# A change to a kernel

A Trainium2 kernel in raw Bass. Each change is traced through the code before it is run; then its result is given, and at the end why.

## The inputs

The reference program's inputs, by name, type and shape:

~~~text
x: float32 [32, 32, 256]
ctx_1024: float32 [32, 257, 256]
mask_BxSxS_ik0: int32 [32, 32, 32]
mask_BxS2_if0: int32 [32, 257]
L0_xattn_Wq1: float32 [256, 512]
L0_xattn_Wk1: float32 [256, 512]
L0_xattn_Wv1: float32 [256, 512]
L0_xattn_Wk2: float32 [256, 512]
L0_xattn_Wv2: float32 [256, 512]
L0_xattn_Wo: float32 [512, 256]
L0_xattn_bo: float32 [256]
L0_attn_Wq: float32 [256, 256]
L0_attn_bq: float32 [256]
L0_attn_Wk: float32 [256, 256]
L0_attn_bk: float32 [256]
L0_attn_Wv: float32 [256, 256]
L0_attn_bv: float32 [256]
L0_attn_Wg: float32 [256, 256]
L0_attn_bg: float32 [256]
L0_attn_gamma: float32 [16]
L0_ffn_gate_w: float32 [8, 256]
L0_ffn_gate_b: float32 [8]
L0_ffn_w1: float32 [8, 256, 1024]
L0_ffn_b1: float32 [8, 1024]
L0_ffn_w2: float32 [8, 1024, 256]
L0_ffn_b2: float32 [8, 256]
L0_ffn_sw1: float32 [256, 1024]
L0_ffn_sb1: float32 [1024]
L0_ffn_sw2: float32 [1024, 256]
L0_ffn_sb2: float32 [256]
L1_xattn_sa_w: float32 [6, 4, 256, 256]
L1_xattn_sa_b: float32 [6, 4, 256]
L1_xattn_ca_w: float32 [6, 4, 256, 256]
L1_xattn_ca_b: float32 [6, 4, 256]
L1_xattn_ln_g: float32 [6, 3, 256]
L1_xattn_ln_b: float32 [6, 3, 256]
L1_xattn_w1: float32 [6, 256, 1024]
L1_xattn_b1: float32 [6, 1024]
L1_xattn_w2: float32 [6, 1024, 256]
L1_xattn_b2: float32 [6, 256]
L1_attn_Wqkv: float32 [256, 768]
L1_attn_Wo: float32 [256, 256]
L1_attn_bo: float32 [256]
L1_ffn_g1: float32 [256]
L1_ffn_be1: float32 [256]
L1_ffn_mix_w: float32 [256, 256]
L1_ffn_mix_b: float32 [256]
L1_ffn_g2: float32 [256]
L1_ffn_be2: float32 [256]
L1_ffn_router_w: float32 [256, 8]
L1_ffn_w1: float32 [8, 256, 1024]
L1_ffn_b1: float32 [8, 1024]
L1_ffn_w2: float32 [8, 1024, 256]
L1_ffn_b2: float32 [8, 256]
L2_xattn_Wk: float32 [256, 256]
L2_xattn_bk: float32 [256]
L2_xattn_Wv: float32 [256, 256]
L2_xattn_bv: float32 [256]
L2_xattn_Wq: float32 [256, 256]
L2_xattn_bq: float32 [256]
L2_xattn_Woff: float32 [80, 256]
L2_xattn_boff: float32 [80]
L2_xattn_Wo: float32 [256, 256]
L2_xattn_bo: float32 [256]
L2_attn_proj_mat: float32 [16, 128]
L2_attn_Wq: float32 [256, 256]
L2_attn_bq: float32 [256]
L2_attn_Wk: float32 [256, 256]
L2_attn_bk: float32 [256]
L2_attn_Wv: float32 [256, 256]
L2_attn_bv: float32 [256]
L2_attn_Wo: float32 [256, 256]
L2_attn_bo: float32 [256]
L2_ffn_w_gate: int32 [768, 256]
L2_ffn_w_up: int32 [768, 256]
L2_ffn_w_down: int32 [256, 768]
L3_xattn_Wq: float32 [256, 256]
L3_xattn_bq: float32 [256]
L3_xattn_Wkv: float32 [512, 256]
L3_xattn_bkv: float32 [512]
L3_xattn_q_gamma: float32 [16]
L3_xattn_q_beta: float32 [16]
L3_xattn_k_gamma: float32 [16]
L3_xattn_k_beta: float32 [16]
L3_xattn_Wproj: float32 [256, 256]
L3_xattn_bproj: float32 [256]
L3_attn_a_logit: float32 [256]
L3_attn_W_dx: float32 [272, 256]
L3_attn_b_dx: float32 [256]
L3_attn_W_x: float32 [272, 256]
L3_attn_b_x: float32 [256]
L3_attn_W_gx: float32 [256, 256]
L3_attn_b_gx: float32 [256]
L3_attn_W_ga: float32 [256, 256]
L3_attn_b_ga: float32 [256]
L3_attn_W_o: float32 [256, 256]
L3_attn_b_o: float32 [256]
L3_ffn_Wq: float32 [256, 256]
L3_ffn_bq: float32 [256]
L3_ffn_Wk: float32 [256, 256]
L3_ffn_bk: float32 [256]
L3_ffn_Wv: float32 [256, 256]
L3_ffn_bv: float32 [256]
L3_ffn_Wp: float32 [256, 256]
L3_ffn_bp: float32 [256]
L3_ffn_Wr: float32 [15, 256]
L3_ffn_br: float32 [15]
L3_ffn_Ws: float32 [2, 256]
L3_ffn_bs: float32 [2]
L3_ffn_temperature: float32 [16, 1, 1]
L3_ffn_query_embedding: float32 [16, 1, 16]
~~~

## The kernel

This version passes the check below. Parts that the changes do not touch are left out, as marked.

~~~python
from contextlib import ExitStack
import numpy as np
import concourse.bass as bass
from concourse import mybir
F32 = mybir.dt.float32
I32 = mybir.dt.int32
ALU = mybir.AluOpType
ACT = mybir.ActivationFunctionType
AX = mybir.AxisListType
P = 128
NB = 32
LQ = 32
LK = 257
D = 256
DC = D // P
GB = P // LQ
# ... lines 17 to 102 left out
WA, WB, WC = 6144, 4096, 2048
# ... lines 104 to 120 left out
    def link(ins, behind=0):
        count[0] += 1
        ins.then_inc(sem, 1)
        if count[0] > behind:
            eng.wait_ge(sem, count[0] - behind)
# ... lines 126 to 128 left out
def layer_norm(eng, link, v, s, n, out, x, stats):
    link(v.bn_stats(stats[:, 0:6], x))
    v.bn_aggr(stats[:, 6:8], stats[:, 0:6]).then_inc(s["var_ready"], 1)
    eng.wait_ge(s["power_ready"], n + 1)
    return v.tensor_scalar(out, x, stats[:, 6:7], stats[:, 8:9], ALU.subtract, ALU.mult)
def power(E, pool, s, n, out, x, add, exponent="minus_half"):
    pool.wait_ge(s["var_ready"], n + 1)
    E.nc.gpsimd.tensor_scalar(out, x, add, None, ALU.add).then_inc(s["added_eps"], 1)
    pool.wait_ge(s["added_eps"], n + 1)
# ... lines 138 to 140 left out
    E.nc.gpsimd.tensor_tensor(out, out, e, ALU.pow).then_inc(s["power_ready"], 1)
# ... lines 142 to 145 left out
    E.nc.all_engine_barrier(sem_only=True)
def send_for(E, name, pairs):
    if name not in E.loads:
        E.loads[name] = (E.st.enter_context(E.nc.semaphore(f"{name}_weights")), len(pairs))
# ... lines 150 to 164 left out
def joint_attention(E, tag, wq, wkT, wv, wo, own_w, rows, ctx_rows, value_weights, send_later):
    nc, ps = E.nc, E.ps
    dh = 64
    M = 8 * dh // P
# ... lines 169 to 171 left out
    KW = LK - 1
# ... lines 173 to 186 left out
    jobs = [j for it in sorted(order) for part in order[it] for j in part]
    number = {(k, a): i for i, (k, a, _) in enumerate(jobs)}
    evacuated = [sum(j[2] == e for j in jobs[:i + 1]) for i, (_, _, e) in enumerate(jobs)]
    with ExitStack() as st:
# ... lines 191 to 195 left out
        qT, KT = sb("qT", [P, 2, M, P]), sb("KT", [P, 2, GB, M, LQ])
# ... lines 197 to 203 left out
        def wait_evacuated(eng, n):
            eng.wait_ge(s["evac_" + jobs[n][2]], evacuated[n])
        def live(K):
            return REST + dh * (K % 2), dh * (1 - K % 2)
        with nc.Block(no_gpsimd_drain=True) as block:
            @block.sync
            def _(sp):
                def load(g):
                    sp.dma_start(E.ctx[:, g % 2], E.ctx_dram[g]).then_inc(s[f"ctx{g % 2}"], 16)
                for K in range(T):
                    if K >= 3:
                        sp.wait_ge(s["job_done"], number["PC", K - 3] + 1)
# ... lines 216 to 228 left out
                sp.wait_ge(s["ctx0"], 16 * (NG // 2 - 1))
                sp.wait_ge(s["rel_stored"], 16 * NG)
            @block.tensor
            def _(pe):
# ... lines 233 to 238 left out
                def job(kind, arg):
# ... lines 240 to 272 left out
                    last.then_inc(s["job_done"], 1)
                def wide_queries(g, c):
# ... lines 275 to 279 left out
                    for i in range(M):
                        for t in range(2):
                            half = slice(dh * t, dh * (t + 1))
                            last = mm(bank(n + t)[:, i * P:(i + 1) * P], wkT[half, i, c * P:(c + 1) * P], qT[half, g % 2, i], start=True, stop=True)
                            if i == M - 1:
                                last.then_inc(s["job_done"], 1)
# ... lines 286 to 354 left out
            def _(dve):
                v = nc.vector
                link = chain(dve, s["dve_step"])
                def normalise(g):
                    if g:
                        dve.wait_ge(s["job_done"], number["n", g - 1] + 1)
                    layer_norm(dve, link, v, s, g, n_sb[:], E.x[:, g], stats).then_inc(s["n_ready"], 1)
                def take(kind, arg):
                    n = number[kind, arg]
                    dve.wait_ge(s["job_done"], n + 1)
# ... lines 365 to 447 left out
            def _(act):
                a = nc.scalar.activation
                def take(kind, arg):
                    n = number[kind, arg]
                    act.wait_ge(s["job_done"], n + 1)
                    o = bank(n)
                    if kind == "n":
                        if arg:
                            act.wait_ge(s["job_done"], number["rest", 2 * arg - 1] + 1)
                        last = nc.scalar.copy(nT[:].rearrange("p c t -> p (c t)"), o[:, 0:D])
                    elif kind == "k1":
                        if arg >= 2:
                            act.wait_ge(s["scores_done"], GB * (arg - 1))
                        last = nc.scalar.copy(KT[:, arg % 2], o.rearrange("p (m j q) -> p j m q", m=M, j=GB))
# ... lines 462 to 464 left out
                    last.then_inc(s["evac_act"], 1)
                def exponentials(K):
# ... lines 467 to 473 left out
                    for t in range(2):
                        a(probs[:, K % 2, t, dh:dh + KS], ps[:, SCORE + t, 0:KS], ACT.Exp, bias=negmax[:, K % 2, t:t + 1], accum_out=sums[:, K % 3, t:t + 1]).then_inc(s["exp_done"], 1)
# ... lines 476 to 480 left out
                def copy_turned(K):
                    g, j = K // GB, K % GB
                    act.wait_ge(s["turned"], K + 1)
                    if j == 0 and g >= 2:
                        act.wait_ge(s["job_done"], number["y", g - 2] + 1)
# ... lines 486 to 493 left out
                            if e == "act":
                                take(kind, arg)
                    if 0 <= it - 2 < T:
                        copy_turned(it - 2)
        end_round(nc, handles)
def context_attention(E, tag, wq, wk, wv, wo, rows, bq, bk, norm, last_v):
    nc, ps = E.nc, E.ps
    U = DC * GB
# ... lines 502 to 514 stand in the diff
    jobs, at, by_unit = [], {}, {}
    for it in its:
        placed = []
        if 0 <= it - 2 < UNITS:
            placed.append((it - 2, "T", None, "act"))
        if it >= U and it % U == 3:
            placed.append((it // U - 1, "Y", None, "dve"))
        if it // U + 1 < NG:
            placed += [(it // U + 1, *job) for job in prep[it % U]]
        if it % 2 and 0 <= it - 3 < UNITS:
            placed.append(((it - 3) // 2, "PV", None, "dve"))
        by_unit[it] = [(len(jobs) + i, *job) for i, job in enumerate(placed)]
        for job in placed:
            at[job[:3]] = len(jobs)
            jobs.append(job)
    evacuated = []
    seen = {"dve": 0, "act": 0}
    for job in jobs:
        seen[job[3]] += 1
# ... lines 534 to 541 stand in the diff
        qblk = sb("qblk", [P, 2, DC, GB, 2 * LQ])
        KT, V = sb("KT", [P, 2, DC, GB * KW]), sb("V", [P, 2, GB, KC, D])
        probs, pT = sb("probs", [P, 2, 2, 4, KW]), sb("pT", [P, 4, 2, KC, P])
        negmax, totals, last_e, rates = (sb(n, [P, 2, 2, 4]) for n in ("negmax", "totals", "last_e", "rates"))
        blend, attnT, ytmp = sb("blend", [P, 2, LQ]), sb("attnT", [P, DC, P]), sb("ytmp", [P, D])
        qsq, qrs = sb("qsq", [P, D]), sb("qrs", [P, D])
        sq, rstd = sb("sq", [P, 2, DC, 2 * KW]), sb("rstd", [P, DC, 2 * KW])
        last_b, last_k, last_r, less_last = sb("last_b", [P, DC, NB]), sb("last_k", [P, DC, NB]), sb("last_r", [P, DC, NB]), sb("less_last", [P, DC, NB])
        def need_evacuated(eng, tile, kind, arg=None):
            name, n = evacuated[at[tile, kind, arg]]
            eng.wait_ge(s[name], n)
        def need_job(eng, tile, kind, arg=None):
            eng.wait_ge(s["job_done"], at[tile, kind, arg] + 1)
# ... lines 555 to 557 left out
        with nc.Block(no_gpsimd_drain=True) as blk:
            @blk.sync
            def _(sp):
                for tile in range(1, NG):
                    if tile >= 2:
                        need_job(sp, tile - 2, "V", GB - 1)
                    sp.dma_start(E.ctx[:, tile % 2, :, 0:GB * KW], E.ctx_rel[tile]).then_inc(s[f"ctx{tile % 2}"], 16)
                sp.wait_ge(s["ctx0"], 16 * (NG // 2 - 1))
                sp.wait_ge(s["ctx1"], 16 * (NG // 2))
            @blk.tensor
            def _(pe):
                mm, tr = nc.tensor.matmul, nc.tensor.transpose
                def job(n, tile, kind, arg, e):
                    o = ps[:, RING + n % RB]
                    if n >= RB:
                        pe.wait_ge(s[evacuated[n - RB][0]], evacuated[n - RB][1])
                    if kind == "T":
                        last = transposes(o, tile)
                    elif kind == "PV":
                        last = values(o, 2 * tile)
                    elif kind == "n":
                        pe.wait_ge(s["n_ready"], tile + 1)
                        for c in range(DC):
                            last = tr(o[:, c * P:(c + 1) * P], n_sb[:, c * P:(c + 1) * P], E.c("ident"))
                    elif kind == "q":
                        need_evacuated(pe, tile, "n")
                        for m in range(DC):
                            for c in range(DC):
                                last = mm(o[:, m * P:(m + 1) * P], wq[:, c, m * P:(m + 1) * P], nT[:, c], start=c == 0, stop=c == DC - 1)
                    elif kind == "qvar":
                        need_evacuated(pe, tile, "q")
                        last = mm(o[:, 0:D], E.c("head_ones"), qsq[:], start=True, stop=True)
                    elif kind == "K":
# ... lines 591 to 593 left out
                        for c in range(DC):
                            last = mm(o, wk[:, c, m * P:(m + 1) * P], E.ctx[:, tile % 2, c, 2 * i * KW:2 * (i + 1) * KW], start=c == 0, stop=c == DC - 1)
                    elif kind == "kvar":
                        m, i = arg
                        pe.wait_ge(s["norm_sq"], (tile * 2 + i) * DC + m + 1)
                        last = mm(o, E.c("head_ones"), sq[:, i, m], start=True, stop=True)
                    elif kind == "V":
                        for b in range(KC):
                            first = arg * KW + b * P
                            for c in range(DC):
                                last = mm(o[:, b * D:(b + 1) * D], E.ctx[:, tile % 2, c, first:first + P], wv[:, c], start=c == 0, stop=c == DC - 1)
                    elif kind == "Y":
                        need_evacuated(pe, (tile + 1) * U // 2 - 1, "PV")
                        for c in range(DC):
                            last = mm(o[:, 0:D], attnT[:, c], wo[:, c], start=c == 0, stop=c == DC - 1)
                    last.then_inc(s["job_done"], 1)
                def last_keys():
                    for m in range(DC):
                        for c in range(DC):
                            last = mm(ps[:, LAST, m * NB:(m + 1) * NB], wk[:, c, m * P:(m + 1) * P], E.last[:, c], start=c == 0, stop=c == DC - 1)
                    last.then_inc(s["last_raw"], 1)
                def last_norms():
                    pe.wait_ge(s["last_sq"], 3 * DC)
                    mm(ps[:, LAST, D:D + DC * NB], E.c("head_ones"), last_r[:].rearrange("p m b -> p (m b)"), start=True, stop=True).then_inc(s["last_raw"], 1)
                def scores(K):
                    tile, cc, j = K // U, K % U // GB, K % GB
# ... lines 620 to 626 stand in the diff
                        rows = slice(32 * r, 32 * (r + 1))
                        for a in range(2):
                            last = mm(ps[64 * a:64 * (a + 1), r, 0:KW], qblk[rows, tile % 2, cc, j + a], KT[rows, tile % 2, cc, (j + a) * KW:(j + a + 1) * KW], start=True, stop=True)
                    last.then_inc(s["scores_done"], 1)
                def transposes(o, K):
                    half, j = K // GB, K % GB
                    pe.wait_ge(s["scaled"], K + 1)
                    for i in range(2):
# ... lines 635 to 637 left out
                def values(o, K):
                    tile, cc, j = K // U, K % U // GB, K % GB
                    need_evacuated(pe, K + 1, "T")
                    if K % U == 0:
                        need_evacuated(pe, tile, "V", GB - 1)
                    for a in range(2):
                        for c in range(KC):
                            for r in range(4):
                                last = mm(o[32 * r:32 * (r + 1), a * 64:(a + 1) * 64], V[:, tile % 2, j + a, c, cc * P + 32 * r:cc * P + 32 * (r + 1)],
# ... lines 647 to 657 left out
            def _(dve):
                v = nc.vector
                link = chain(dve, s["dve_step"])
                def normalise(tile):
                    layer_norm(dve, link, v, s, tile, n_sb[:], E.x[:, tile], stats).then_inc(s["n_ready"], 1)
                def block_diagonal(q, par):
                    for m in range(DC):
                        last = v.tensor_tensor(
                            qblk[:, par, m].rearrange("p j (h q) -> p j h q", h=2), q[:, m].rearrange("p (j q) -> p j q", j=GB).unsqueeze(2).to_broadcast([P, GB, 2, LQ]),
                            E.c("qmask32").unsqueeze(1).unsqueeze(3).to_broadcast([P, GB, 2, LQ]), ALU.mult)
                    return last
                def take(n, tile, kind, arg, e):
                    if kind == "kvar":
                        if arg[0] == 0:
# ... lines 672 to 677 stand in the diff
                    dve.wait_ge(s["job_done"], n + 1)
                    q2 = qT[:].rearrange("p m t -> p (m t)")
                    if kind == "PV":
                        own_heads(o, 2 * tile)
                        return
                    if kind == "q":
                        for m in range(DC):
# ... lines 685 to 695 stand in the diff
                        last = v.tensor_copy(V[:, tile % 2, arg], o.rearrange("p (b d) -> p b d", b=KC))
                    elif kind == "Y":
                        v.tensor_tensor(ytmp[:], o[:, 0:D], rows["bo"], ALU.add).then_inc(s["evac_dve"], 1)
                        need_evacuated(dve, tile, "Y")
                        v.tensor_tensor(E.x[:, tile], ytmp[:], E.x[:, tile], ALU.add).then_inc(s["stored"], 1)
                        return
                    last.then_inc(s["evac_dve"], 1)
                unscaled = []
# ... lines 704 to 709 stand in the diff
                        link(last)
                        for m in range(DC):
                            for j in (2 * i, 2 * i + 1):
                                seq = tile * GB + j
                                last = v.tensor_scalar(KT[:, tile % 2, m, j * KW:(j + 1) * KW], KT[:, tile % 2, m, j * KW:(j + 1) * KW], less_last[:, m, seq:seq + 1], None, ALU.add)
                        last.then_inc(s["keys_ready"], 1)
                    unscaled.clear()
                def last_shift():
                    dve.wait_ge(s["last_rate"], 1)
                    link(v.scalar_tensor_tensor(last_k[:], last_k[:], norm[2], last_r[:], ALU.mult, ALU.mult))
                    link(v.tensor_scalar(last_k[:], last_k[:], norm[3], None, ALU.add))
                    link(v.tensor_scalar(less_last[:], last_k[:], -1.0, norm[3], ALU.mult, ALU.add))
                def maxima(K):
# ... lines 723 to 725 left out
                    link(v.tensor_reduce(peak, ps[:, 0:4, 0:KW], AX.X, ALU.max, negate=True))
                    v.tensor_scalar(peak, peak, 0.0, None, ALU.min).then_inc(s["max_ready"], 1)
                def pair_rates(K):
                    half, j = K // GB, K % GB
                    dve.wait_ge(s["exp_done"], 2 * K + 4)
                    dve.wait_ge(s["last_exp"], K // 2 + 1)
# ... lines 732 to 734 left out
                def own_heads(o, K):
                    tile, cc, j = K // U, K % U // GB, K % GB
                    if K % U == 0 and tile:
                        need_job(dve, tile - 1, "Y")
                    if K:
                        need_evacuated(dve, K // 2 - 1, "PV")
                    both = o[:, 0:P].rearrange("p (j h q) -> p j h q", j=2, h=2)
                    seq = tile * GB + j
                    last_share = last_v[:, cc, seq:seq + 2].unsqueeze(2).to_broadcast([P, 2, LQ])
# ... lines 744 to 747 left out
                for it in its:
# ... lines 749 to 755 left out
                    if it == 3 - U:
                        last_shift()
# ... lines 758 to 765 left out
                dve.wait_ge(s["stored"], NG)
            @blk.gpsimd
            def _(pool):
                def scale(K):
                    pool.wait_ge(s["rates_ready"], K // 2 + 1)
                    half, j = K // GB, K % GB
                    at = slice(2 * (j % 2), 2 * (j % 2) + 2)
                    nc.gpsimd.tensor_tensor(probs[:, half % 2, j // 2, at], probs[:, half % 2, j // 2, at], rates[:, half % 2, j // 2, at].unsqueeze(2).to_broadcast([P, 2, KW]), ALU.mult).then_inc(s["scaled"], 1)
                power(E, pool, s, 0, stats[:, 8:9], stats[:, 7:8], 1e-5)
                for it in its:
                    if 0 <= it - 1 < UNITS and it % 2:
                        scale(it - 1)
                        scale(it)
                    if it % U == U - 1 and it // U + 2 < NG:
                        power(E, pool, s, it // U + 2, stats[:, 8:9], stats[:, 7:8], 1e-5)
            @blk.scalar
            def _(act):
                a = nc.scalar.activation
                def take(n, tile, kind, arg, e):
                    o = ps[:, RING + n % RB]
# ... lines 786 to 795 stand in the diff
                        need(act, "keys_ready", tile * 2 + i)
                        a(rstd[:, m], o, ACT.Ln, scale=1.0 / 16, bias=E.c("eps5")).then_inc(s["evac_act"], 1)
# ... lines 798 to 803 stand in the diff
                    act.wait_ge(s["job_done"], n + 1)
                    if kind == "T":
                        if tile >= 4:
                            need_job(act, tile // 2 - 2, "PV")
# ... lines 808 to 826 stand in the diff
                    for m in range(DC):
                        raw = ps[:, LAST, m * NB:(m + 1) * NB]
                        a(last_b[:, m], raw, ACT.Identity, bias=bk[:, m:m + 1]).then_inc(s["last_sq"], 1)
                        a(last_r[:, m], raw, ACT.Square, bias=bk[:, m:m + 1]).then_inc(s["last_sq"], 1)
                        a(last_k[:, m], raw, ACT.Identity, bias=bk[:, m:m + 1]).then_inc(s["last_sq"], 1)
                def last_rates():
                    act.wait_ge(s["last_raw"], 2)
                    a(last_r[:].rearrange("p m b -> p (m b)"), ps[:, LAST, D:D + DC * NB], ACT.Ln, scale=1.0 / 16, bias=E.c("eps5")).then_inc(s["last_log"], 1)
                    act.wait_ge(s["last_log"], 1)
                    a(last_r[:], last_r[:], ACT.Exp, scale=-0.5).then_inc(s["last_rate"], 1)
                def exponentials(K):
                    j, half = K % GB, K // GB
                    act.wait_ge(s["max_ready"], K // 2 + 1)
                    if K >= U:
                        need_job(act, K + 1 - U, "T")
                    for r in range(4):
                        a(probs[:, half % 2, j // 2, r], ps[:, r, 0:KW], ACT.Exp, bias=negmax[:, half % 2, j // 2, r:r + 1], accum_out=totals[:, half % 2, j // 2, r:r + 1]).then_inc(s["exp_done"], 1)
                    a(last_e[:, half % 2, j // 2], negmax[:, half % 2, j // 2], ACT.Exp).then_inc(s["last_exp"], 1)
# ... lines 845 to 858 left out
def self_attention(E, tag, w, bq=None, bk=None, rope=None, unit_norm=False, query_scale=None, decay=None, bv_row=None, gate_row=None,
                   bv_cols=None, bo=None, heads_gate=None):
    nc, ps = E.nc, E.ps
    SC, VAL, RING, RB = 0, 2, 6, 2
# ... lines 863 to 866 left out
    engine_of = {"n": "act", "qk": "act", "v": "dve" if bv_row is not None else "act",
                 "rot": "dve", "gate": "dve", "norm": "act"}
    kinds = ["qk", "n", "v"] + (["rot"] if rope else []) + (["gate"] if gated else []) + (["norm"] if norms else [])
    jobs = [("n", 0)]
    for step in range(NG):
        jobs += [(k, step + (k == "n")) for k in kinds if k != "n" or step + 1 < NG]
    number = {j: i for i, j in enumerate(jobs)}
    evacuated = []
    seen = {"dve": 0, "act": 0}
    for kind, _ in jobs:
        seen[engine_of[kind]] += 1
        evacuated.append(("evac_" + engine_of[kind], seen[engine_of[kind]]))
    with ExitStack() as st:
        s, handles = signals(st, nc, tag, "n_ready job_done evac_dve evac_act rotated squared logs rstd_ready qblk_ready scores_done shifted exp_done pT_ready "
                             "pv_done attn_ready cosine_ready turned attnT_ready y_ready y_taken gate_in gate_ready scored gate_exp v_stored v_spread0 v_spread1 dve_step var_ready added_eps power_ready")
# ... lines 882 to 887 left out
        V, qblk = sb("V", [3, GB, D]), sb("qblk", [2, DC, GB, 2 * LQ])
# ... lines 889 to 899 left out
        def wait_job(eng, kind, tile):
            eng.wait_ge(s["job_done"], number[kind, tile] + 1)
# ... lines 902 to 905 left out
        with nc.Block(no_gpsimd_drain=True) as block:
            @block.tensor
            def _(pe):
                mm, tr = nc.tensor.matmul, nc.tensor.transpose
                def job(kind, g):
                    n = number[kind, g]
                    o = bank(n)
                    if n >= RB:
                        pe.wait_ge(s[evacuated[n - RB][0]], evacuated[n - RB][1])
# ... lines 915 to 936 left out
                    last.then_inc(s["job_done"], 1)
                def scores(g):
                    pe.wait_ge(s["qblk_ready"], g + 1)
# ... lines 940 to 998 left out
            def _(dve):
                v = nc.vector
                link = chain(dve, s["dve_step"])
                def statistics(g):
                    link(v.bn_stats(stats[:, g, 0:6], E.x[:, g]))
                    v.bn_aggr(stats[:, g, 6:8], stats[:, g, 0:6]).then_inc(s["var_ready"], 1)
                def normalise(g):
                    dve.wait_ge(s["power_ready"], g + 1)
# ... lines 1007 to 1045 left out
                def square(g):
                    q2 = qk[:, g % 2].rearrange("p a b -> p (a b)")[:, 0:norm_cols]
                    if not rope:
                        wait_evacuated(dve, "qk", g)
                    v.tensor_tensor(tmp[:, 0:norm_cols], q2, q2, ALU.mult).then_inc(s["squared"], 1)
                def scale(g):
                    q2 = qk[:, g % 2].rearrange("p a b -> p (a b)")[:, 0:norm_cols]
                    dve.wait_ge(s["rstd_ready"], g + 1)
                    if unit_norm:
                        own = qk[:, g % 2, 2:4].rearrange("p a b -> p (a b)")
# ... lines 1056 to 1060 left out
                        last.then_inc(s["qblk_ready"], 1)
# ... lines 1062 to 1066 left out
                def two_heads(g):
# ... lines 1068 to 1070 left out
                    last.then_inc(s["qblk_ready"], 1)
# ... lines 1072 to 1149 left out
            def _(sp):
                for g in range(NG):
# ... lines 1152 to 1156 left out
                    for b in range(4):
                        sp.dma_start(V[LQ * b:LQ * (b + 1), g % 3], E.value_rows[g].rearrange("(j p) d -> p j d", j=GB)).then_inc(s[f"v_spread{g % 2}"], 16)
# ... lines 1159 to 1170 left out
            def _(act):
                a = nc.scalar.activation
                def take(kind, g):
# ... lines 1174 to 1192 left out
                    elif kind == "norm":
                        if g:
                            act.wait_ge(s["qblk_ready"], g)
                        a(rstd[:, 0:norm_cols], o[:, 0:norm_cols], ACT.Ln, bias=E.c("eps6" if unit_norm else "zero")).then_inc(s["evac_act"], 1)
                        wait_evacuated(act, "norm", g)
                        a(rstd[:, 0:norm_cols], rstd[:, 0:norm_cols], ACT.Exp, scale=-0.5).then_inc(s["rstd_ready"], 1)
                        return
                    last.then_inc(s["evac_act"], 1)
# ... lines 1201 to 1249 left out
def feature_major(E, tag, nT):
    nc, ps = E.nc, E.ps
    HALVES = [range(0, NG // 2), range(NG // 2, NG)]
    with ExitStack() as st:
# ... lines 1254 to 1256 left out
        with nc.Block(no_gpsimd_drain=True) as block:
# ... lines 1258 to 1274 left out
            def _(dve):
                v = nc.vector
                link = chain(dve, s["dve_step"])
                for tiles in HALVES:
# ... lines 1279 to 1283 left out
                    last.then_inc(s["var_ready"], 1)
                for i, tiles in enumerate(HALVES):
                    dve.wait_ge(s["power_ready"], i + 1)
# ... lines 1287 to 1289 left out
def mlp_block(E, s, bufs, nT, steps, chunks, func, glu=False, loads=(), norm=None):
# ... lines 1291 to 1295 left out
    with nc.Block(no_gpsimd_drain=True) as block:
# ... lines 1297 to 1337 left out
        def _(act):
            for i, step in enumerate(steps):
                if i >= 2:
                    act.wait_ge(s["down_done"], (i - 1) * TH)
                for m in range(chunks):
# ... lines 1343 to 1348 left out
                    else:
                        nc.scalar.activation(hid[:, i % 2, m], ps[:, n % 4], func, bias=step["b1"](m)).then_inc(s["hid_ready"], 1)
# ... lines 1351 to 1357 left out
        def _(dve):
            v = nc.vector
            link = chain(dve, s["dve_step"])
            def add(i):
# ... lines 1362 to 1370 left out
                if norm:
# ... lines 1372 to 1382 left out
                    last.then_inc(s["var_ready"], 1)
                    dve.wait_ge(s["power_ready"], i + 1)
# ... lines 1385 to 1404 left out
def expert_layer(E, tag, w12, b1, func, gating, pre=None, shared=None, behind=None, behind_all=None, norm_to=None):
# ... lines 1406 to 1419 left out
    gw, gb, kind, comb, b2 = gating
    HALVES = [range(0, NG // 2), range(NG // 2, NG)]
    TURNS, MIXED, LOGITS, RANKS, COMB, Y = ([0, 1] if pre else [0, 1, 2, 3]), [2, 3, 6, 7], 4, 5, 4, 6
# ... lines 1423 to 1428 left out
    WB = len(weights)
    EARLY = WB - 1 if T else WB
    with ExitStack() as st:
# ... lines 1432 to 1438 left out
        sc, eq, one1, one2, both, t8, where = (sb(n, [NG, NE]) for n in ("sc", "eq", "one1", "one2", "both", "t8", "where"))
# ... lines 1440 to 1450 left out
        with nc.Block(no_gpsimd_drain=True) as block:
# ... lines 1452 to 1625 left out
            def _(pool):
                made = 0
                def norm(tiles):
# ... lines 1629 to 1653 left out
            def _(act):
# ... lines 1655 to 1664 left out
                for n in range(N):
                    if n >= 2:
                        act.wait_ge(s["down_done"], n - 1)
                    for h in range(2):
                        act.wait_ge(s["up_done"], 2 * n + h + 1)
                        for i in range(4):
                            m = 4 * h + i
                            bias = E.cols[:, shared_b1 + m:shared_b1 + m + 1] if block_of(n) is None else b1_sb[:, block_of(n) % WB, m:m + 1]
# ... lines 1673 to 1677 left out
            def _(dve):
# ... lines 1679 to 1681 left out
                def statistics(x, tiles):
# ... lines 1683 to 1687 left out
                    last.then_inc(s["var_ready"], 1)
                def await_power():
                    powers[0] += 1
                    dve.wait_ge(s["power_ready"], powers[0])
# ... lines 1692 to 1812 left out
                def gathered_sum(g):
# ... lines 1814 to 1816 left out
                    if norm_to is not None:
                        link(v.bn_stats(stats[:, g, 0:6], E.x[:, g]))
                        last = v.bn_aggr(stats[:, g, 6:8], stats[:, g, 0:6])
                        if g >= NG - 2:
                            last.then_inc(s["var_ready"], 1)
# ... lines 1822 to 1865 left out
def decoder_layers(E, A):
    nc, ps = E.nc, E.ps
    KC = 2
    VC = GB * KC
    KW = KC * P
    U = DC * GB
    RING, RB = 4, 4
# ... lines 1873 to 1896 left out
    with ExitStack() as st:
# ... lines 1898 to 1902 left out
        nT, qT, qblk = sb("nT", [DC, P]), sb("qT", [DC, P]), sb("qblk", [2, DC, GB, 2 * LQ])
        KT, V = sb("KT", [2, DC, GB * KW]), sb("V", [2, VC, D])
# ... lines 1905 to 1925 left out
        jobs, at = [], {}
# ... lines 1927 to 1953 left out
        def need_evacuated(eng, pos, kind, arg=None):
            name, n = evacuated[at[pos, kind, arg]]
            eng.wait_ge(s[name], n)
        def need_job(eng, pos, kind, arg=None):
            eng.wait_ge(s["job_done"], at[pos, kind, arg] + 1)
# ... lines 1959 to 1963 left out
        with nc.Block(no_gpsimd_drain=True) as blk:
            @blk.sync
            def _(sp):
# ... lines 1967 to 1969 left out
                for step in range(N):
                    if step < NPOS:
                        if step >= 2:
                            need_job(sp, step - 2, "V", GB - 1)
                        sp.dma_start(E.ctx[:, step % 2, :, 0:GB * KW], E.ctx_rel[step % NG]).then_inc(s[f"ctx{step % 2}"], 16)
# ... lines 1975 to 2000 left out
            def _(pe):
                mm, tr = nc.tensor.matmul, nc.tensor.transpose
                def job(n, step, u, kind, arg, engine):
                    o = ps[:, RING + n % RB]
                    if n >= RB:
                        pe.wait_ge(s[evacuated[n - RB][0]], evacuated[n - RB][1])
                    if kind in ("T", "PV"):
                        (transposes if kind == "T" else values)(o, *ca_unit(arg)).then_inc(s["job_done"], 1)
# ... lines 2009 to 2081 left out
                    last.then_inc(s["job_done"], 1)
                def scores(k, pos, cc, j):
                    tile = pos % NG
                    if k % U == 0:
                        pe.wait_ge(s["qblk_ready"], pos + 1)
# ... lines 2087 to 2115 left out
            def _(dve):
# ... lines 2117 to 2119 left out
                def norm_statistics(o, kind, n, tile):
# ... lines 2121 to 2125 left out
                    v.bn_aggr(stats[kind][:, 6:8], stats[kind][:, 0:6]).then_inc(s["var_ready"], 1)
                    norms[0] += 1
                    return norms[0]
                def norm_apply(kind, count, tile):
                    y = ytmp[kind][:]
                    dve.wait_ge(s["power_ready"], count)
# ... lines 2132 to 2135 left out
                def take(n, step, u, kind, arg, engine):
# ... lines 2137 to 2139 left out
                    dve.wait_ge(s["job_done"], n + 1)
# ... lines 2141 to 2166 left out
                    else:
                        norm = {"Y": "ca", "S7": "sa", "D3": "dm"}[kind]
# ... lines 2169 to 2176 left out
                def pair_rates(k, pos, cc, j):
                    dve.wait_ge(s["exp_done"], 2 * k + 4)
                    dve.wait_ge(s["last_exp"], k // 2 + 1)
# ... lines 2180 to 2182 left out
                def own_heads(o, n, k, pos, cc, j):
# ... lines 2184 to 2187 left out
                    seq = GB * tile + j
# ... lines 2189 to 2191 left out
                def own_queries(pos):
# ... lines 2193 to 2197 left out
                    last.then_inc(s["qblk_ready"], 1)
# ... lines 2199 to 2241 left out
            def _(pool):
# ... lines 2243 to 2246 left out
                def scale(k, pos, cc, j):
                    pool.wait_ge(s["rates_ready"], k // 2 + 1)
                    at = slice(2 * (j % 2), 2 * (j % 2) + 2)
                    nc.gpsimd.tensor_tensor(probs[:, cc, j // 2, at], probs[:, cc, j // 2, at], rates[:, cc, j // 2, at].unsqueeze(2).to_broadcast([P, 2, KW]), ALU.mult).then_inc(s["scaled"], 1)
# ... lines 2251 to 2262 left out
            def _(act):
                a = nc.scalar.activation
                def take(n, step, u, kind, arg, engine):
# ... lines 2266 to 2268 left out
                    act.wait_ge(s["job_done"], n + 1)
                    if kind == "T":
# ... lines 2271 to 2273 left out
                        nc.scalar.copy(pT[:, k % 4].rearrange("p t c x -> p (t c x)"), o).then_inc(s["evac_act"], 1)
# ... lines 2275 to 2302 left out
                    last.then_inc(s["evac_act"], 1)
                def exponentials(k, pos, cc, j):
# ... lines 2305 to 2307 left out
                    for r in range(4):
                        a(probs[:, cc, j // 2, r], ps[:, r, 0:KW], ACT.Exp, bias=negmax[:, cc, j // 2, r:r + 1], accum_out=totals[:, cc, j // 2, r:r + 1]).then_inc(s["exp_done"], 1)
                    a(last_e[:, cc, j // 2], negmax[:, cc, j // 2], ACT.Exp).then_inc(s["last_exp"], 1)
# ... lines 2311 to 2378 left out
NS = NK * LQ
def sampled_attention(E, A, pack, bo):
    nc, ps = E.nc, E.ps
    T = NB
    PAIR, BACK, RING = 2, 4, 6
# ... lines 2384 to 2411 left out
    jobs = [j for it in sorted(order) for j in order[it]]
    number = {(k, a): i for i, (k, a, _) in enumerate(jobs)}
    evacuated = [sum(j[2] == e for j in jobs[:i + 1]) for i, (_, _, e) in enumerate(jobs)]
    with ExitStack() as st:
# ... lines 2416 to 2424 left out
        edge, own = sb("edge", [P, 2, NS]), sb("own", [P, 4, NB])
# ... lines 2426 to 2439 left out
        def wait_evacuated(eng, n):
            eng.wait_ge(s["evac_" + jobs[n][2]], evacuated[n])
        with nc.Block(no_gpsimd_drain=True) as blk:
            @blk.sync
            def _(sp):
                def load_ctx(K):
                    sp.dma_start(ctxs[:, K % 4], A["ctx_keys"][K]).then_inc(s[f"ctx{K % 4}"], 16)
                def store(g):
                    sp.wait_ge(s["ix_ready"], 2 * g + 2)
                    for i in range(2):
                        sp.dma_start(positions[i, g].rearrange("j (r q) -> r j q", q=LQ), ix[:, g % 2, i].rearrange("r (j q) -> r j q", q=LQ)).then_inc(s["stored"], 16)
                def load_spots(g):
                    sp.wait_ge(s["stored"], 32 * (g + 1))
# ... lines 2453 to 2458 left out
                def spread(K):
                    if K % GB == 0:
                        sp.wait_ge(s["stored"], 32 * (K // GB + 1))
# ... lines 2462 to 2467 left out
                sp.wait_ge(s["stored"], 32)
# ... lines 2469 to 2471 left out
                for K in range(4, 7):
# ... lines 2473 to 2475 left out
                    sp.wait_ge(s["job_done"], number["KV", (K - 4, 1)] + 1)
                    load_ctx(K)
                for it in range(T):
# ... lines 2479 to 2482 left out
                    if it + 7 < T:
                        sp.wait_ge(s["job_done"], number["KV", (it + 3, 1)] + 1)
# ... lines 2485 to 2489 left out
                sp.wait_ge(s["job_done"], number["KV", (T - 1, 1)] + 1)
# ... lines 2491 to 2493 left out
            def _(pe):
# ... lines 2495 to 2519 left out
                def job(kind, arg):
# ... lines 2521 to 2556 left out
                    last.then_inc(s["job_done"], 1)
# ... lines 2558 to 2571 left out
            def _(dve):
# ... lines 2573 to 2580 left out
                def normalise(g):
                    if g:
                        dve.wait_ge(s["job_done"], number["n", g - 1] + 1)
                    layer_norm(dve, link, v, s, g, n_sb[:], E.x[:, g], stats).then_inc(s["n_ready"], 1)
                def take(kind, g):
                    dve.wait_ge(s["job_done"], number[kind, g] + 1)
# ... lines 2587 to 2590 left out
                def sample_points(g):
# ... lines 2592 to 2605 left out
                    if g >= 2:
                        dve.wait_ge(s["stored"], 32 * (g - 1))
# ... lines 2608 to 2611 left out
                def own_keys():
                    o = take("own", None)
                    v.tensor_tensor(own[:], o[:, 0:4 * NB].rearrange("p (g k) -> p g k", g=4), part("cols")[:, 9:13].unsqueeze(2).to_broadcast([P, 4, NB]), ALU.add).then_inc(s["evac_dve"], 1)
# ... lines 2615 to 2618 left out
                def products(K):
                    g, j = K // GB, K % GB
                    dve.wait_ge(s["skv_copied"], 4 * (K + 1))
                    if j == 0:
                        dve.wait_ge(s["evac_dve"], evacuated[number["q", g]])
                        if g:
                            dve.wait_ge(s["job_done"], number["sel", g - 1] + 1)
# ... lines 2626 to 2643 left out
                def blend(K):
# ... lines 2645 to 2649 left out
                    if j == 0 and g >= 2:
                        dve.wait_ge(s["job_done"], number["y", g - 2] + 1)
# ... lines 2652 to 2727 left out
            def _(act):
                a = nc.scalar.activation
                def distances(K, c):
# ... lines 2731 to 2736 left out
                    a(B[:, K % NBUF] if c else near[K % 2], B[:, K % NBUF], ACT.Abs, bias=col(c)).then_inc(s["abs_done"], 1)
                def take(kind, arg):
                    n = number[kind, arg]
                    act.wait_ge(s["job_done"], n + 1)
# ... lines 2741 to 3041 left out
def gated_mlp(E, w_ints, up, down):
    nc = E.nc
    HC = HID // P
    with ExitStack() as st:
        s, handles = signals(st, nc, "glu", MLP_SIGNALS)
        t, pre = signals(st, nc, "deq", "scaled")
        nT = st.enter_context(nc.sbuf_tensor("glu_nT", [P, DC, NG * P], F32))
# ... lines 3049 to 3059 left out
        mlp_block(E, s, (hid, sil), nT, steps, HC, None, glu=True)
# ... lines 3061 to 3132 left out
                v.tensor_scalar(keep[:], keep[:], -1.0, 1.0, ALU.mult, ALU.add).then_inc(s["var_ready"], 1)
# ... lines 3134 to 3183 left out
def build(nc, A, only=None):
    with ExitStack() as st:
        def sb(name, shape, dt=F32):
            return st.enter_context(nc.sbuf_tensor(name, shape, dt))
        E = Core()
        E.nc, E.st, E.loads = nc, st, {}
        E.ps = st.enter_context(nc.psum_tensor("banks", [P, 8, 512], F32))
        E.x, E.h = sb("x_state", [P, NG, D]), sb("h_state", [P, NG, D])
        E.z = E.h
        E.ctx = sb("ctx_tiles", [P, 2, DC, CT])
        E.ctx_dram = A["ctx"]
        E.wA, E.wB, E.wC = sb("weights_a", [P, WA]), sb("weights_b", [P, WB]), sb("weights_c", [P, WC])
        E.rA, E.rB, E.rC = (sb(f"rows_{k}", [P, ROW, D]) for k in "abc")
# ... lines 3197 to 3200 left out
        E.last = sb("last_keys", [P, DC, NB])
        proj = sb("proj", [P, 8, P])
        E.cols = cols
        E.c = lambda n: const[:, CONST_AT[n][0]:sum(CONST_AT[n])]
        E.col = lambda n: cols[:, COL_AT[n][0]:sum(COL_AT[n])]
        E.small = lambda n: small[:, SMALL_AT[n][0]:sum(SMALL_AT[n])].rearrange("p (c n) -> p c n", c=DC)
        E.short = lambda n: short[:, SHORT_AT[n][0]:sum(SHORT_AT[n])]
# ... lines 3208 to 3227 left out
        E.sorted_rows = nc.dram_tensor("sorted_rows", (NBLK, P, D), F32).ap()
        E.scattered = st.enter_context(nc.semaphore("rows_scattered"))
        E.gathered = [st.enter_context(nc.semaphore(f"rows_gathered_{g}")) for g in range(NG)]
        E.sorted_out = nc.dram_tensor("sorted_out", (NBLK, P, D), F32).ap()
        E.ctx_rel = nc.dram_tensor("ctx_rel", (NG, P, DC, GB * (LK - 1)), F32).ap()
        E.value_rows = nc.dram_tensor("value_rows", (NG, P, D), F32).ap()
        E.positions = nc.dram_tensor("positions", (2, NG, GB, 16 * NK * LQ), F32).ap()
# ... lines 3235 to 3250 left out
        E.layer = layer_buffers(E, sb)
# ... lines 3252 to 3296 left out
        if run(9):
            with ExitStack() as own:
                cw = [own.enter_context(nc.sbuf_tensor(f"centred{i}", [P, DC, D], F32)) for i in range(2)]
                cb = own.enter_context(nc.sbuf_tensor("centred_bias", [P, 4], F32))
                last_v = own.enter_context(nc.sbuf_tensor("last_values", [P, DC, NB], F32))
                wq, wk, wv, wp = at(L3x)
                prepare_centred(E, (wq, wk), cw, (E.col("L3_xattn_bq"), E.col("L3_xattn_bkv")[:, 0:2]), cb, wv, E.col("L3_xattn_bkv")[:, 2:4], last_v)
                context_attention(E, "l3x", cw[0][:], cw[1][:], wv, wp, {"bv": E.rB[:, 0], "bo": E.rB[:, 1]}, bq=cb[:, 0:2], bk=cb[:, 2:4],
                                norm=[E.col(n) for n in ("q_gamma", "q_beta", "k_gamma", "k_beta")], last_v=last_v)
# ... lines 3306 to 3324 left out
    a.update(sa={}, ca={})
# ... lines 3326 to 3386 left out
~~~

## The check

Each version is built for the chip and then run in the instruction-level simulator with its race detector on. The run must end, and the outputs must be finite and agree with the reference within bounds. A version can fail by a data race, a semaphore race, a deadlock, NaN or inf, wrong values, a read of memory that it has not written, or a refusal by the build. The simulator fills memory that was never written with NaN and refuses most reads of bytes that still belong to an earlier tile.

## Change 1, to the kernel above

~~~diff
--- before.py
+++ after.py
@@ -502,13 +502,13 @@
     KC = 2
     KW = KC * P
     LAST, RING, RB = 3, 4, 4
-    prep = [[("K", (0, 0), "act"), ("K", (1, 0), "act")],
-            [("K", (0, 1), "act"), ("K", (1, 1), "act")],
+    prep = [[("K", (0, 0), "dve"), ("K", (1, 0), "dve")],
+            [("K", (0, 1), "dve"), ("K", (1, 1), "dve")],
             [("kvar", (0, 0), "act"), ("n", None, "act")],
             [("kvar", (1, 0), "act"), ("V", 0, "dve")],
             [("kvar", (0, 1), "act"), ("q", None, "dve")],
             [("kvar", (1, 1), "act"), ("V", 1, "dve")],
-            [("qvar", None, "dve"), ("V", 2, "dve")],
+            [("qvar", None, "act"), ("V", 2, "dve")],
             [("V", 3, "dve")]]
     UNITS = NG * U
     its = range(-U, UNITS + U)
@@ -534,8 +534,8 @@
         evacuated.append(("evac_" + job[3], seen[job[3]]))
     with ExitStack() as st:
         s, handles = signals(st, nc, tag, "n_ready job_done evac_dve evac_act scores_done max_ready exp_done rates_ready scaled "
-                             "stored last_exp last_sq last_raw last_log last_rate last_shift "
-                             "ctx1 ctx0 dve_step act_step norm_sq logs rstd_ready keys_ready var_ready added_eps power_ready")
+                             "qblk_ready stored last_exp last_sq last_raw last_log last_rate last_shift "
+                             "ctx1 ctx0 dve_step act_step norm_sq rstd_ready keys_ready var_ready added_eps power_ready")
         def sb(name, shape):
             return st.enter_context(nc.sbuf_tensor(f"{tag}_{name}", shape, F32))
         n_sb, stats, nT, qT = sb("n", [P, D]), sb("stats", [P, 9]), sb("nT", [P, DC, P]), sb("qT", [P, DC, P])
@@ -620,7 +620,7 @@
                     if not K:
                         pe.wait_ge(s["last_rate"], 1)
                     if K % U == 0:
-                        need_evacuated(pe, tile, "qvar")
+                        pe.wait_ge(s["qblk_ready"], tile + 1)
                         pe.wait_ge(s["keys_ready"], (tile + 1) * 2)
                     need(pe, "exp_done", 2 * K)
                     for r in range(4):
@@ -672,6 +672,13 @@
                             scale_keys()
                         else:
                             unscaled.append((tile, arg[1]))
+                    if kind == "qvar":
+                        q2 = qT[:].rearrange("p m t -> p (m t)")
+                        dve.wait_ge(s["rstd_ready"], tile * 3 + 3)
+                        link(v.scalar_tensor_tensor(qrs[:], q2, norm[0], qrs[:], ALU.mult, ALU.mult))
+                        link(v.tensor_scalar(q2, qrs[:], norm[1], None, ALU.add))
+                        block_diagonal(qT, tile % 2).then_inc(s["qblk_ready"], 1)
+                        return
                     if e != "dve":
                         return
                     o = ps[:, RING + n % RB]
@@ -685,11 +692,12 @@
                             last = v.tensor_scalar(qT[:, m], o[:, m * P:(m + 1) * P], bq[:, m:m + 1], None, ALU.add)
                         link(last)
                         last = v.tensor_tensor(qsq[:], q2, q2, ALU.mult)
-                    elif kind == "qvar":
-                        dve.wait_ge(s["rstd_ready"], tile * 3 + 3)
-                        link(v.scalar_tensor_tensor(qrs[:], q2, norm[0], qrs[:], ALU.mult, ALU.mult))
-                        link(v.tensor_scalar(q2, qrs[:], norm[1], None, ALU.add))
-                        last = block_diagonal(qT, tile % 2)
+                    elif kind == "K":
+                        m, i = arg
+                        dve.wait_ge(s["norm_sq"], (tile * 2 + i) * DC + m + 1)
+                        seq = tile * GB + 2 * i
+                        own = last_b[:, m, seq:seq + 2].unsqueeze(2).to_broadcast([P, 2, KW])
+                        last = v.tensor_tensor(KT[:, tile % 2, m, 2 * i * KW:2 * (i + 1) * KW].rearrange("p (j k) -> p j k", j=2), o.rearrange("p (j k) -> p j k", j=2), own, ALU.add)
                     elif kind == "V":
                         if arg == 0 and tile >= 2:
                             need_job(dve, (tile - 1) * U // 2 - 1, "PV")
@@ -704,6 +712,7 @@
                 def scale_keys():
                     for tile, i in unscaled:
                         dve.wait_ge(s["rstd_ready"], tile * 3 + 1 + i)
+                        need_evacuated(dve, tile, "K", (DC - 1, i))
                         kk = [KT[:, tile % 2, m, 2 * i * KW:2 * (i + 1) * KW] for m in range(DC)]
                         for m in range(DC):
                             last = v.scalar_tensor_tensor(kk[m], kk[m], norm[2], rstd[:, m], ALU.mult, ALU.mult)
@@ -786,10 +795,11 @@
                     if kind == "qvar":
                         act.wait_ge(s["job_done"], n + 1)
                         if tile:
-                            need_evacuated(act, tile - 1, "qvar")
-                        a(qrs[:], o[:, 0:D], ACT.Ln, scale=1.0 / 16, bias=E.c("eps5")).then_inc(s["logs"], 1)
-                        act.wait_ge(s["logs"], tile + 1)
+                            act.wait_ge(s["qblk_ready"], tile)
+                        a(qrs[:], o[:, 0:D], ACT.Ln, scale=1.0 / 16, bias=E.c("eps5")).then_inc(s["evac_act"], 1)
+                        need_evacuated(act, tile, "qvar")
                         a(qrs[:], qrs[:], ACT.Exp, scale=-0.5).then_inc(s["rstd_ready"], 1)
+                        return
                     if kind == "kvar":
                         m, i = arg
                         act.wait_ge(s["job_done"], n + 1)
@@ -798,6 +808,18 @@
                         if m == DC - 1:
                             need_evacuated(act, tile, "kvar", arg)
                             a(rstd[:], rstd[:], ACT.Exp, scale=-0.5).then_inc(s["rstd_ready"], 1)
+                        return
+                    if kind == "K":
+                        m, i = arg
+                        act.wait_ge(s["job_done"], n + 1)
+                        if tile:
+                            need_job(act, tile - 1, "kvar", (m, i))
+                        elif arg == (0, 0):
+                            act.wait_ge(s["last_sq"], 3 * DC)
+                        for a2 in range(2):
+                            seq, at2 = tile * GB + 2 * i + a2, slice(a2 * KW, (a2 + 1) * KW)
+                            last = a(sq[:, i, m, at2], o[:, at2], ACT.Square, bias=last_b[:, m, seq:seq + 1])
+                        last.then_inc(s["norm_sq"], 1)
                         return
                     if e != "act":
                         return
@@ -808,19 +830,6 @@
                         last = nc.scalar.copy(pT[:, tile % 4].rearrange("p t c x -> p (t c x)"), o)
                     elif kind == "n":
                         last = nc.scalar.copy(nT[:].rearrange("p c t -> p (c t)"), o[:, 0:D])
-                    else:
-                        m, i = arg
-                        if tile:
-                            need_job(act, tile - 1, "kvar", (m, i))
-                        elif arg == (0, 0):
-                            act.wait_ge(s["last_sq"], 3 * DC)
-                        for a2 in range(2):
-                            seq, at2 = tile * GB + 2 * i + a2, slice(a2 * KW, (a2 + 1) * KW)
-                            last = a(sq[:, i, m, at2], o[:, at2], ACT.Square, bias=last_b[:, m, seq:seq + 1])
-                        last.then_inc(s["norm_sq"], 1)
-                        for a2 in range(2):
-                            seq, at2 = tile * GB + 2 * i + a2, slice(a2 * KW, (a2 + 1) * KW)
-                            last = a(KT[:, tile % 2, m, (2 * i + a2) * KW:(2 * i + a2 + 1) * KW], o[:, at2], ACT.Identity, bias=last_b[:, m, seq:seq + 1])
                     last.then_inc(s["evac_act"], 1)
                 def last_squares():
                     act.wait_ge(s["last_raw"], 1)
~~~

### Trace

**Step 1. Hunks in order.**
- `prep`: the four K jobs move from "act" to "dve"; `qvar` moves from "dve" to "act". This alters `evacuated` and the ring PSUM banks 4..7.
- Signals: `qblk_ready` is added, `logs` is dropped.
- PE `scores`: the wait on `qvar` evacuation becomes `qblk_ready >= tile + 1`.
- DVE `take`: a `qvar` block goes ahead of the engine test (qT, qrs, qblk), the old branch is removed, and a K branch is added (bank o, last_b, KT).
- `scale_keys`: a self wait for K's evacuation is added.
- ACT `qvar`: it waits on `qblk_ready`, increments `evac_act`, and returns.
- ACT `kvar`/K: a `return` is added; K is reduced to the squares, placed ahead of the engine test, and the KT write is removed.

**Step 2. Do the increments match the counts?** `evacuated` counts one increment per job on its named engine. K on DVE falls through to `last.then_inc(s["evac_dve"], 1)`, once. ACT's K branch increments only `norm_sq` and returns. `qvar` increments `evac_act` on the Ln, and DVE returns with only `qblk_ready`. `kvar` keeps its Ln increment. Nothing is doubled or missing. Other users take their name and value from the table.

**Step 3. `norm_sq` values.** Jobs run K(0,0), K(1,0), K(0,1), K(1,1), with arg = (m, i). DVE waits for `(tile*2+i)*DC+m+1`: tile 0 gives 1, 2, 3, 4; tile 1 gives 5..8; tile 7 gives 29..32. ACT increments once per job in that order, on the second Square. ACT is a strict FIFO, so the first Square is covered. All increments come from one engine.

**Step 4. The bank shared by ACT and DVE.** PE writes o, ACT squares it after `job_done >= n+1`, and DVE reads after both `job_done` and `norm_sq`. The Trainium skill's PSUM page makes even read against read on one bank a collision, so the second wait matters, and it is present. PE reuses the bank only after `evac_dve` for job n, which follows both readers. For `qvar` only ACT's Ln reads the bank, and `evac_act` sits on that Ln.

**Step 5. The new DVE operand.** o is [P, 512] with KW = 256, viewed as [P, 2, 256]. `own` is last_b[:, m, seq:seq+2] broadcast to the same shape, with seq = tile*4 + 2*i. KT's slice is 2*i*256 to 2*(i+1)*256, 512 elements. One input is PSUM, one SBUF, and the output is fp32 SBUF, which is legal. The values equal the old Identity with bias for seq and seq+1. last_b is written by ACT before `last_sq` reaches 6; ACT waits for that before its first Square, and DVE's first read follows `norm_sq >= 1`. The read is initialised and ordered.

**Step 6. KT reuse.** Tile 2's first K job is at it = 8 and writes KT[:, 0]. Tile 0's last scores call is K = 6, covering units 6 and 7. DVE waits for `job_done` of a K job that PE issues in iteration 8, and matmuls complete in program order. If scores(6) stands in PE's iteration 6, as the unit numbering indicates, it is finished. The PE loop is left out, so its place is not printed.

KT read after write: could `scale_keys` read stale data from its own engine? The engine page says the drain does not protect this. The added `need_evacuated(dve, tile, "K", (DC - 1, i))` waits for K(1,i), and K(0,i) precedes it in DVE order. K(1,0) is issued at slot 0 and scaling is at slot 4, so the wait can be met. PE still reads KT only after `keys_ready`.

**Step 7. qrs and qblk.** `rstd_ready` rises at slots 3, 5 and 6: values 1, 2, 3 for tile 0 and 4, 5, 6 for tile 1. DVE waits for tile*3+3, matching `qvar`. Both qrs operations are linked before `block_diagonal`. ACT's next Ln waits `qblk_ready >= tile`, which means the previous tile's block is complete: for tile 1 that is 1. PE's first score for tile 0 waits for 1, and for tile 7 waits for 8. ACT's Exp waits for its own Ln through `need_evacuated(act, tile, "qvar")`, replacing `logs`; no printed line of this function still uses `logs`. qsq is read by PE before `job_done`, then ACT, then `rstd_ready`, so the removed DVE `job_done` wait leaves no gap. `q2` is defined locally in the new block.

qblk parity: tile 2's write at it = 14 overwrites tile 0's block. DVE has by then waited for tile 2's q job, issued long after tile 0's scores.

**Step 8. Can the new DVE-on-ACT wait close a cycle?** DVE's take of K now waits for ACT's take at slots 0 and 1. ACT's earlier obligations are T(it-2) and perhaps `exponentials(it)`, which needs DVE's `maxima`. The previous version already made DVE's `qvar` take wait for ACT's take at slot 6, also even. If `maxima` came after DVE's takes while ACT did exponentials first, slot 6 would already have hung. The same reasoning covers pair_rates(it-2), needed by T ahead of ACT's take. At slot 1, T(it-2) needs a pair finished two iterations before, so it adds no tighter need.

One placement is specific to slot 0. `scores(tile*U)` waits for `keys_ready`, raised by a `scale_keys` call in left-out lines. If that call stood after DVE's takes in slot 0, and PE did scores before jobs, DVE waiting for K's `job_done` would hang. Half 1 is appended at slot 5, so slots 6 and 7 are available for the call. The printed lines do not settle it.

**Step 9. Ring flow and sq.** Around it = 8 the jobs are T, K, K, T, K, K, PV. The sixth waits for the second's DVE evacuation, whose Square precedes it on ACT; none of these needs a later PE job. sq reuse is guarded by `need_job(act, tile - 1, "kvar", (m, i))`, retained. rstd reuse is still guarded by `keys_ready`.

**Step 10. Weighing.** No printed line gives a race, a count error or an illegal operand. The riskiest new access is DVE's PSUM read of the K bank beside ACT's Squares, closed by `dve.wait_ge(s["norm_sq"], ...)`. The self read of KT is closed by the added evacuation wait. The remaining doubt is a hang from unseen loop order at slot 0. The forecast is a pass.

Verdict before the run: it passes the check (chance of passing: 84 in 100).

### Result

The version passed the check. It also gave the right result on a Trainium2 chip.

## Why change 1 passed

A near version failed with a data race:

~~~text
PsumBankConflict: PSUM bank conflict (core 0): DVE READ(banks) and the earlier Activation READ(banks) both use PSUM bank 4, partitions 0-31, and nothing orders them: the earlier instruction is Activation instruction #3337 and engine DVE is only synchronized with Activation instructions through #3336.
Prior Instruction I-48624 : ACT Activation wait:S[l3x_last_sq]>=6 out=[dt.float32@l3x_sq_set:[[2048, 128], [1, 256]]] in=[dt.float32@banks_set+2048:[[4096, 128], [1, 256]], dt.float32@l3x_last_b_set:[[64, 128], [1, 1]], 1, 0] func=ActivationFunctionType.Square 
[cut]
~~~

From that version to this one:

~~~diff
--- before.py
+++ after.py
@@ -572,7 +572,4 @@
                     if n >= RB:
                         pe.wait_ge(s[evacuated[n - RB][0]], evacuated[n - RB][1])
-                        if jobs[n - RB][1] == "K":
-                            before, (m, i) = jobs[n - RB][0], jobs[n - RB][2]
-                            pe.wait_ge(s["norm_sq"], (before * 2 + i) * DC + m + 1)
                     if kind == "T":
                         last = transposes(o, tile)
@@ -698,6 +695,5 @@
                     elif kind == "K":
                         m, i = arg
-                        if tile == 0:
-                            dve.wait_ge(s["last_sq"], 3 * DC)
+                        dve.wait_ge(s["norm_sq"], (tile * 2 + i) * DC + m + 1)
                         seq = tile * GB + 2 * i
                         own = last_b[:, m, seq:seq + 2].unsqueeze(2).to_broadcast([P, 2, KW])
~~~

The easiest place to break is the bank of a K job. In the kernel before the change ACT alone read it, Squares and then the Identity copies, so one queue ordered both reads. Now ACT takes the Squares and DVE takes the biased copy of the same `o`. Both are released by the same `job_done`, so that wait does not order them against each other. `dve.wait_ge(s["norm_sq"], (tile * 2 + i) * DC + m + 1)` does: ACT raises `norm_sq` on the second Square of each K job, and the DVE read starts only afterwards.

The near version had only `dve.wait_ge(s["last_sq"], 3 * DC)`, and that for tile 0 alone. This orders `last_b` but not the bank. Its message names a DVE read and an ACT read of bank 4. The ACT instruction is a Square at `banks_set+2048` (2048 / 512 = bank 4), with the first column of `last_b`. That is the first Square of K(0, 0) of tile 0. The DVE access is likely the new K copy, since its instruction is not printed. DVE was synchronized only through #3336, just before the Square #3337.

The deciding rule is in the message and in the Trainium skill's PSUM page: two engines on one bank and quadrant collide, reads against reads included. The chip run gave the right result for this version; the near one was not run there.

The trace in hindsight. The forecast was right. Step 4 decided it: it named read against read on the shared bank and closed it with the `norm_sq` wait, whose values step 3 counted correctly as 1 to 4 for tile 0 and 29 to 32 for tile 7. Step 6 rested on the unprinted place of `scores` in the PE loop, and step 8 on the unprinted place of the last `scale_keys` call. The pass settles the hang left open in step 8 and gives no sign of the KT overwrite considered in step 6.

To carry over. When one of two reads of a PSUM bank moves to another engine, look for a wait that orders the two readers. A shared wait on the matmul, or on an SBUF operand, does not order them.
